# A change to a kernel

A Trainium2 kernel in raw Bass. Each change is traced through the code before it is run; then its result is given, and at the end why.

## The inputs

From the reference program:

~~~python
kernel_name = 'mk_flamingo_gated_d4_seqx_r4_3e9163'
~~~

The reference program's inputs, by name, type and shape:

~~~text
x: float32 [4, 512, 256]
ctx_1024: float32 [4, 64, 256]
mask_BxSxS2_bk1: bool [4, 512, 64]
mask_BxS_ik1: int32 [4, 512]
g_xattn: float32 [4]
g_ffn: float32 [4]
L0_xattn_Wq: float32 [256, 1024]
L0_xattn_Wk: float32 [256, 1024]
L0_xattn_Wv: float32 [256, 1024]
L0_xattn_Wo: float32 [1024, 256]
L0_xattn_bo: float32 [256]
L0_ffn_clip_x: float32 [1]
L0_ffn_clip_down: float32 [1]
L0_ffn_w_gate: float32 [704, 256]
L0_ffn_w_up: float32 [704, 256]
L0_ffn_w_down: float32 [256, 704]
L1_xattn_Wq: float32 [256, 256]
L1_xattn_bq: float32 [256]
L1_xattn_Wk: float32 [256, 256]
L1_xattn_bk: float32 [256]
L1_xattn_Wv: float32 [256, 256]
L1_xattn_bv: float32 [256]
L1_ffn_gate_w: float32 [8, 256]
L1_ffn_lb_bias: float32 [8]
L1_ffn_w1: float32 [8, 256, 256]
L1_ffn_w2: float32 [8, 256, 256]
L1_ffn_cfc: float32 [256, 256]
L1_ffn_cproj: float32 [256, 256]
L2_xattn_Wq: float32 [256, 256]
L2_xattn_bq: float32 [256]
L2_xattn_Wk: float32 [256, 256]
L2_xattn_bk: float32 [256]
L2_xattn_Wv: float32 [256, 256]
L2_xattn_bv: float32 [256]
L2_xattn_Wfc: float32 [256, 256]
L2_xattn_bfc: float32 [256]
L2_ffn_w_gate: float32 [256, 8]
L2_ffn_w_expert: float32 [256, 256]
L2_ffn_b_expert: float32 [256]
L3_xattn_ln_l_w: float32 [256]
L3_xattn_ln_l_b: float32 [256]
L3_xattn_ln_c_w: float32 [256]
L3_xattn_ln_c_b: float32 [256]
L3_xattn_Wq: float32 [256, 1024]
L3_xattn_Wkv: float32 [256, 2048]
L3_xattn_Wo: float32 [1024, 256]
L3_xattn_bo: float32 [256]
L3_ffn_router_w: float32 [256, 8]
L3_ffn_w1: float32 [8, 256, 256]
L3_ffn_w2: float32 [8, 256, 256]
L3_ffn_shared_gate_up: float32 [256, 512]
L3_ffn_shared_down: float32 [256, 256]
L3_ffn_shared_gate_w: float32 [256, 1]
~~~

## The kernel

This version passes the check below. Parts that the changes do not touch are left out, as marked.

~~~python
from contextlib import ExitStack
import numpy as np
import concourse.bass as bass
from concourse import mybir
ALU = mybir.AluOpType
ACT = mybir.ActivationFunctionType
AX = mybir.AxisListType
F32 = mybir.dt.float32
F32R = mybir.dt.float32r
BF16 = mybir.dt.bfloat16
# ... lines 11 to 16 stand in the diff
KD = D // P
NB, S = 4, 512
TB = S // P
NT = NB * TB
C = 64
NC_ = NB * C
H, DH = 16, 64
INNER = H * DH
MI = INNER // P
FQ = 704
NFQ = (FQ + P - 1) // P
RFQ = FQ - (NFQ - 1) * P
NE = 8
CAP = 100
EPS = 1e-5
QMAX = 127.0
MAGIC = 1.5 * 2.0 ** 23
FMAX = float(np.finfo(np.float32).max)
ROW = D + 2
REGION = NT * P
NSLOT = NE * REGION
NPAIR = 20
NJ = 2 * NPAIR
PRE = {"pt": [2 + 2 + 4, 17 - 2, 2, 0, 2, -2, 0, 0], "sh": [20, 6, 0, 0, 0, 0, 0, 0],
       "o": [0] * 8, "ln": [1, 0, 0, 0, 0, 0, 0, 0]}
PER = {"pt": [10, 0, 3 + 4, 4, 3, 4, 10, 4], "sh": [4, 0, 1, 1, 1, 0, 4, 2],
       "o": [4, 2, 2, 2, 2, 2, 4, 2], "ln": [1, 0, 1, 1, 1, 1, 1, 1]}
def start_of(pipe, stage):
    return sum(PRE[pipe][s] + NB * PER[pipe][s] for s in range(stage))
def wq_fills(stage):
    return start_of("pt", stage) + (2 if stage == 0 else 0)
class Block:
    def __init__(self, u, i=None):
        self.u, self.i = u, i
    def scaled(self, k, plus=0):
        return self.u * k + plus if self.i is None else self.i * (2 * k) + (self.u * k + plus)
    def fill(self, pipe, stage, k=0):
        first = start_of(pipe, stage) + PRE[pipe][stage] + k
        return self.scaled(PER[pipe][stage], first), (first + self.u * PER[pipe][stage]) % 2
def layers_kernel(nc, I, out):
    ctx = ExitStack()
    with ctx:
        def sb(name, shape, dt=F32):
            return ctx.enter_context(nc.sbuf_tensor(name, shape, dt))
        def sem(name):
            return ctx.enter_context(nc.semaphore(name))
        x = sb("x", [P, NT * D])
        xn = sb("xn", [P, TB * D])
        xnT = sb("xnT", [P, 2, KD, S])
        ctxT = sb("ctxT", [P, KD, NC_])
        ctxnT = sb("ctxnT", [P, KD, NC_])
        mask = sb("mask", [P, NT, C], U8)
        work = sb("work", [P, 4096])
        with nc.sbuf_tensor("area1", [P, 16384], F32) as area1, nc.sbuf_tensor("area2", [P, 12288], F32) as area2, \
                nc.sbuf_tensor("area3", [P, 9216], F32) as area3:
            pass
        wA = sb("wA", [P, 2, 4096], F32R)
        sA = sb("sA", [P, 2, 512], F32R)
        sb("pad1", [P, 1536])
        xnTR = sb("xnTR", [P, 2, 2, KD * S], F32R)
        sB = sb("sB", [P, 2, 512], F32R)
        sb("pad2", [P, 512 + 4096])
        hidR = sb("hidR", [P, 2, 2, 2 * S], F32R)
# ... lines 80 to 98 left out
        rowm = sb("rowm", [P, NT], I32)
        rowf = sb("rowf", [P, NT])
        gw = sb("gw", [P, 3, KD, NE + 1])
        stats = sb("stats", [P, TB, 6])
        mv = sb("mv", [P, NT, 2])
        mvb = sb("mvb", [P, TB, 2])
        var = sb("var", [P, NT])
        rstd = sb("rstd", [P, NT])
        minush = sb("minush", [P, NT])
        lat = sb("lat", [P, NT])
        mx = sb("mx", [P, 2, H])
        sm = sb("sm", [P, 2, H])
        rsm = sb("rsm", [P, 2, H])
        nmx = sb("nmx", [P, TB])
        lg = sb("lg", [P, TB, NE + 1])
        lb = sb("lb", [P, TB, NE])
        v8 = sb("v8", [P, TB, NE])
        i8 = sb("i8", [P, TB, NE], U32)
        i8f = sb("i8f", [P, TB, 2])
        oh = sb("oh", [P, TB, NE])
        oh2 = sb("oh2", [P, TB, NE])
        ohb = sb("ohb", [P, TB, NE], BF16)
        th = sb("th", [P, TB, NE + 1])
        ws = sb("ws", [P, TB, NE])
        sr = sb("sr", [P, 4, TB])
        cnt = sb("cnt", [P, (TB + 1) * NE])
        base = sb("base", [P, NE])
        qs = sb("qs", [P, 16])
        qw = sb("qw", [P, 4, NFQ])
        qd = sb("qd", [P, 4, KD])
        xmm = sb("xmm", [P, 2, NT])
        wK = sb("wK", [P, NT, 2])
        dest = sb("dest", [P, 2, 2 * TB], U32)
        destf = sb("destf", [P, TB, 2])
        tok2 = sb("tok2", [P, NT])
        pcol = sb("pcol", [P, 1])
        iotaj = sb("iotaj", [P, NJ])
        dump0 = sb("dump0", [P, NJ])
        back_f = sb("back_f", [P, 2, 2])
        hmax = sb("hmax", [P, NB * NFQ])
        pt = [ctx.enter_context(nc.psum_tensor(f"pt{i}", [P, 512], F32)) for i in range(2)]
        sh = [ctx.enter_context(nc.psum_tensor(f"sh{i}", [P, 1024], F32)) for i in range(2)]
        ob = [ctx.enter_context(nc.psum_tensor(f"ob{i}", [P, 512], F32)) for i in range(2)]
        gu = [(sh[0][:, 0:512], sh[0][:, 512:1024]), (sh[1][:, 0:512], sh[1][:, 512:1024]),
              (ob[0][:, :], ob[1][:, :]), (pt[0][:, :], pt[1][:, :])]
        xin = work[:, 0:2 * D]
        prob = [work[:, i * 1024:(i + 1) * 1024] for i in range(2)]
        probT = work[:, 2048:3072]
        gate_t = [work[:, i * S:(i + 1) * S] for i in range(4)]
        up_s = [work[:, 2048 + i * S:2048 + (i + 1) * S] for i in range(4)]
        hq = [work[:, i * 2048:i * 2048 + NFQ * S // 2].bitcast(BF16) for i in range(2)]
        keysA = area1[:, 0:8192]
        valsO = area1[:, 8192:16384]
        wq16, wk16, wv16, wo16 = (area2[:, i * 2048:(i + 1) * 2048] for i in range(4))
        kT16 = work[:, 0:2048]
        vD16 = area2[:, 8192:12288].rearrange("p (m b j c) -> p m b j c", m=MI, b=NB, j=2)
        wqT16 = work[:, 2048:4096]
        xn_all = area1[:, 0:4096]
        hall = area1[:, 4096:16384].rearrange("p (f t) -> p f t", f=NFQ)
        qnat = area3[:, 0:NFQ * D * 2 + KD * FQ]
        qint = area3[:, 4608:6912].bitcast(BF16)
        wgT = area3[:, 0:NFQ * P].bitcast(BF16).rearrange("p (k f) -> p k f", k=KD)
        wuT = area3[:, NFQ * P:2 * NFQ * P].bitcast(BF16).rearrange("p (k f) -> p k f", k=KD)
        wdT = area3[:, 2 * NFQ * P:3 * NFQ * P].bitcast(BF16).rearrange("p (f d) -> p f d", f=NFQ)
# ... lines 163 to 168 stand in the diff
                self.kT, self.wT, self.bq, self.A, self.cb, self.V, self.Vt = kT, wT, bq, A, cb, V, Vt
        xn_done = area1[:, 0:4096]
        fold2 = Fold(kT=xn_done[:, 0:512], wT=[xn_done[:, 512:1024]], bq=xn_done[:, 1024:1280],
                     A=area3[:, 8192:8704], cb=area3[:, 8704:8960], V=area2[:, 8192:9216])
        fold4 = Fold(wT=[xn_done[:, 1280 + i * 512:1792 + i * 512] for i in range(3)], kT=xn_done[:, 2816:3328],
                     Vt=xn_done[:, 3328:3840], bq=xn_done[:, 3840:4096],
                     A=area2[:, 9216:9728], cb=area2[:, 11776:12032], V=area2[:, 10240:11264])
        folds = {2: fold2, 4: fold4}
        nat1, nat2 = area2[:, 0:4096], area2[:, 4096:8192]
        natc = area1[:, 8192:9216]
        wexp = area2[:, 11264:11776]
        wv6, wo6 = area1[:, 12800:14848], area2[:, 4096:6144]
        vD6 = area3[:, 0:4096].rearrange("p (m b j c) -> p m b j c", m=MI, b=NB, j=2)
        kT6, wqT6 = area3[:, 4096:6144], area3[:, 6144:8192]
        NFOLD, KEYS6 = 44, 28
        stage5_folds = ((22, 25, 28), (28, 32, 34), (34, 38, 40), (40, 44, 44))
        raw1, raw2 = area2[:, 0:4096], area2[:, 8192:12288]
        gup, down = area2[:, 0:1024], area2[:, 1024:1536]
        cfcT, cprojT = area1[:, 14848:15360], area3[:, 8192:8704]
        xg = nc.dram_tensor("xg", [NSLOT * ROW], F32).ap()
        xg_rows = xg.rearrange("(r c) -> r c", c=ROW)
        yt = nc.dram_tensor("yt", [2 * NT * P + NJ * P, D], F32).ap()
        sorted_x = work[:, 0:8 * ROW].rearrange("p (i q c) -> p i q c", i=4, q=2)
        hpair = [work[:, 2064 + i * 512:2576 + i * 512] for i in range(2)]
        wide = [work[:, 3088 + i * 320:3408 + i * 320].rearrange("p (j e) -> p j e", e=NE) for i in range(2)]
        ej, valid, dump, rowi, woff, back_to = (work[:, 3728 + i * NJ:3728 + (i + 1) * NJ] for i in range(6))
        rowi, woff, back_to = rowi.bitcast(I32), woff.bitcast(I32), back_to.bitcast(U32)
        back_row = work[:, 3968:4048].rearrange("p (r j) -> p r j", r=2)
        per_e = work[:, 4048:4080].rearrange("p (r e) -> p r e", r=4)
        upto = wide[1][:, NE:2 * NE, :]
        sgw = work[:, 4080:4096]
        ypair = [xn[:, i * 512:(i + 1) * 512] for i in range(2)]
        shid = [area2[:, 6144 + i * 1024:7168 + i * 1024] for i in range(2)]
        y_of = [area1[:, i * 2048:(i + 1) * 2048] for i in range(NB)]
        row_parts = {3: ((area2, 0), (area2, 1032), (area2, 2064), (area1, 12800)),
                     7: ((area2, 1536), (area2, 2568), (area2, 3600), (area2, 4632))}
        EARLY = 2
        T7 = [area3[:, 8192:9216].rearrange("p (k t) -> p k t", k=KD), shid[1].rearrange("p (k t) -> p k t", k=KD),
              xnT[:, start_of("ln", 6) % 2 ^ 1], xnT[:, start_of("ln", 6) % 2]]
        shared_order = {3: (0, 1, 2, 3), 7: (1, 0, 2, 3)}
        def xn_rows(stage, u):
            a, o = row_parts[stage][u]
            return a[:, o:o + TB * ROW].rearrange("p (j c) -> p j c", c=ROW)
        def xn_tiles(stage, b):
            nxt, u = (stage, b.u + 1) if b.u + 1 < NB else (stage + 1, 0)
            if nxt in row_parts:
                return lambda j: xn_rows(nxt, u)[:, j, 0:D]
            return lambda j: xn[:, j * D:(j + 1) * D]
        def half_pair(w, g=0):
            return w[:, 0, g * 512:(g + 1) * 512], w[:, 1, g * 512:(g + 1) * 512]
        split2 = [half_pair(w, g) for w in (wA, wB) for g in range(NE)]
        nat12 = [nat[:, g * 512:(g + 1) * 512] for nat in (nat1, nat2) for g in range(NE)]
        moved_T = [area1[:, 9216 + i * 512:9728 + i * 512] for i in range(2)]
        split7 = [(half_pair(wA, g), raw2[:, g * 512:(g + 1) * 512]) for g in range(NE)]
        in_ctx, in_x, in_small, in_wk, in_wv, in_wq, in_wo, in_n, in_c, in_wexp, in_w6, in_w7, in_s7 = map(
            sem, "in_ctx in_x in_small in_wk in_wv in_wq in_wo in_n in_c in_wexp in_w6 in_w7 in_s7".split())
        const_made = sem("const_made")
        pool_step = sem("pool_step")
        gates_ready = sem("gates_ready")
        pt_full, pt_moved = sem("pt_full"), sem("pt_moved")
# ... lines 229 to 257 left out
        x_clip, h_clip, x_int, hq_ready = map(sem, "x_clip h_clip x_int hq_ready".split())
# ... lines 259 to 264 left out
        def fills67():
# ... lines 266 to 274 left out
            for t in range(NT):
# ... lines 276 to 290 left out
        straight = [Block(u) for u in range(NB)]
# ... lines 292 to 296 left out
        def _(sp):
# ... lines 298 to 311 left out
            load(x[:, :].rearrange("p (t d) -> p t d", t=NT),
# ... lines 313 to 342 left out
            for e in range(NE):
                sp.dma_start(xg[e * NT * P * D:(e + 1) * NT * P * D],
                             I["x"].rearrange("b t d -> (b t d)")).then_inc(xg_filled, 16)
            sp.dma_start(xg[NSLOT * D:NSLOT * ROW], I["x"].rearrange("b t d -> (b t d)")[0:2 * NSLOT]).then_inc(xg_filled, 16)
            def moe(stage):
# ... lines 348 to 368 left out
                for b in range(NB):
                    sp.dma_start(y_of[b].rearrange("p (t c) -> p t c", t=TB),
                                 yt[b * 2 * S:(b + 1) * 2 * S, :].rearrange("(t p w) d -> p t (w d)", p=P, w=2)).then_inc(
# ... lines 372 to 392 left out
        def _(pool):
# ... lines 394 to 406 left out
            for t, step, base0, mult in ((iota8, 1, 0, 0), (iotaj, 1, 0, 0), (dump0, P, 2 * NT * P, 1),
# ... lines 408 to 410 left out
            def rsqrt(n, given):
                pool.tensor_tensor(rstd[:, n], var[:, n], minush[:, n], ALU.pow).then_inc(given, 1)
# ... lines 413 to 422 left out
            def to_int(a, o, inv):
                pool.tensor_scalar(a, a, inv, QMAX, ALU.mult, ALU.min)
                pool.drain()
                pool.tensor_scalar(a, a, -QMAX - 1.0, MAGIC, ALU.max, ALU.add)
                pool.drain()
                pool.tensor_scalar(o, a, MAGIC, None, ALU.subtract).then_inc(q_int, 1)
# ... lines 429 to 439 left out
            def largest(k):
                pool.wait_ge(q_amax, k + 1)
                pool.partition_all_reduce(qs[:, k + 2:k + 3], qs[:, k:k + 1], P, RMAX).then_inc(q_top, 1)
            largest(0)
            pool.memset(hmax[:, :], 0.0).then_inc(gu_taken, 4)
            def gate_up(b):
                for f in range(NFQ):
# ... lines 447 to 449 left out
                    pool.tensor_tensor(hall[0:r, f, bass.ds(b.scaled(S), S)], gate_t[slot][0:r, :],
# ... lines 451 to 481 left out
            pool.memset(area3[:, 0:4096], 0.0).then_inc(v_zeroed, 1)
# ... lines 483 to 486 left out
            for b in range(NB):
                n = slice(b * TB, (b + 1) * TB)
                pool.wait_ge(ln_var, 6 * NB + b + 1)
                pool.tensor_tensor(rstd[:, n], var[:, n], minush[:, n], ALU.pow)
                pool.drain()
                pool.tensor_tensor(lat[:, n], rstd[:, n], rstd[:, n], ALU.mult)
# ... lines 493 to 499 left out
                pool.tensor_tensor(rstd[:, n], rstd[:, n], lat[:, n], ALU.mult).then_inc(ln_rstd, 1)
# ... lines 501 to 515 left out
        def _(pe):
# ... lines 517 to 700 left out
            def attend1(stage):
# ... lines 702 to 730 left out
                for b in straight:
# ... lines 732 to 746 left out
                    for pair in range(2):
                        m, oslot = b.fill("o", stage, pair)
                        o_slot(m)
                        for q in range(2):
                            j = 2 * pair + q
                            mm = pe.matmul(ob[oslot][:, q * D:(q + 1) * D],
                                           probT[0:C, (b.u % 2) * S + j * P:(b.u % 2) * S + (j + 1) * P],
# ... lines 754 to 817 left out
            def moe(stage, r, width):
                w_up, w_back = (wA, wB) if stage == 3 else (wB, wA)
                def shared_up(b, parts=range(PER["sh"][stage])):
                    xT = [T(stage, Block(shared_order[stage][b.u]))[:, k, :] for k in range(KD)]
                    for f in parts:
                        n, slot = b.fill("sh", stage, f)
                        sh_slot(n)
                        for g in range(2):
# ... lines 826 to 829 left out
                            mm = product(sh[slot][:, g * S:(g + 1) * S], lhs, xT)
                        mm.then_inc(sh_full, 1)
                def shared_back(b):
                    w = cprojT if stage == 3 else down
                    pe.wait_ge(sh_taken, b.fill("sh", stage, PER["sh"][stage] - 1)[0] + 1)
                    for pair in range(2):
                        n, slot = b.fill("o", stage, pair)
                        o_slot(n)
                        for q in range(2):
                            j = 2 * pair + q
                            mm = product(ob[slot][:, q * D:(q + 1) * D],
                                         [shid[b.u % 2][:, f * S + j * P:f * S + (j + 1) * P] for f in range(2)],
# ... lines 842 to 973 left out
            for b in range(NB):
                pe.wait_ge(x_int, b + 1)
                transposes(n, n % 2, [((P, k * S + j * P, k * S + (j + 1) * P),
                                       xqi[:, (b % 2) * 1024 + j * D + k * P:(b % 2) * 1024 + j * D + (k + 1) * P])
# ... lines 978 to 980 left out
            def gate_up(b):
                for f in range(NFQ):
                    pe.wait_ge(gu_half, b.scaled(NFQ, f + 1))
                    for w, wT in ((0, wgT), (1, wuT)):
                        mm = product(gu[(b.u * NFQ + f) % 4][w], [wT[:, k, f * P:(f + 1) * P] for k in range(KD)],
                                     [xqT[:, k, bass.ds(b.scaled(S), S)] for k in range(KD)])
# ... lines 987 to 999 left out
            for b in straight:
                pe.wait_ge(hq_ready, b.u + 1)
                for pair in range(2):
                    n, slot = b.fill("o", 1, pair)
                    o_slot(n)
                    for q in range(2):
                        j = 2 * pair + q
                        for f in range(NFQ):
                            r = RFQ if f == NFQ - 1 else P
                            mm = pe.matmul(ob[slot][:, q * D:(q + 1) * D],
                                           hq[b.u % 2][0:r, f * S + j * P:f * S + (j + 1) * P],
# ... lines 1011 to 1045 left out
        def _(act):
            def full(n):
                act.wait_ge(pt_full, n + 1)
            def move(n, slot, dst, r=P, cols_=512, cast=None):
                full(n)
                src = pt[slot][:, :] if cast is None else pt[slot][:, :].bitcast(cast)
                act.copy(dst, src[0:r, 0:cols_]).then_inc(pt_moved, 1)
            def norm_move(stage, b, k0, to_stage=None):
                par = b.fill("ln", stage)[1]
                for k in range(KD):
                    n, slot = b.fill("pt", stage, k0 + k)
                    full(n)
                    if (to_stage or stage) == 6:
                        act.activation(xnT[:, par, k, :], pt[slot][:, :], ACT.Identity, bias=cols[:, 12 + k:13 + k],
                                       scale=cols[:, 10 + k:11 + k]).then_inc(pt_moved, 1)
                    else:
                        act.copy(xnT[:, par, k, :], pt[slot][:, :]).then_inc(pt_moved, 1)
# ... lines 1063 to 1065 left out
            def fold16(stage):
                n0 = start_of("sh", stage)
                for e in range(4):
                    act.wait_ge(sh_full, n0 + e + 1)
                    src = sh[(n0 + e) % 2][:, 0:512]
                    if e < 2:
                        act.activation(kT16[:, e * 1024:e * 1024 + 512], src, ACT.Copy, scale=DH ** -0.5).then_inc(sh_half, 1)
                    else:
                        for j in range(2):
                            a = act.copy(vD16[64 * j:64 * j + 64, 4 * e - 8:4 * e - 6, :, j, :],
# ... lines 1076 to 1080 left out
                for m in range(MI):
                    n = n0 + 4 + m
                    act.wait_ge(sh_full, n + 1)
                    act.copy(keysA.rearrange("p (kb h c) -> p kb h c", kb=KD * NB, h=H)[:, :, 2 * m, :],
                             sh[n % 2][:, 0:512].rearrange("p (kb c) -> p kb c", c=C)).then_inc(sh_half, 1)
                if stage == 0:
# ... lines 1087 to 1090 left out
                    act.copy(qs[:, 14:16], clips[:, :]).then_inc(gates_ready, 1)
                for m in range(MI):
# ... lines 1093 to 1095 left out
                    if m == 0:
                        act.copy(dst, sh[n % 2][:, 0:512]).then_inc(sh_half, 1)
                    else:
                        act.activation(dst, sh[n % 2][:, 0:512], ACT.Identity, bias=0.0,
                                       scale=gates[:, stage // 2:stage // 2 + 1]).then_inc(sh_half, 1)
            def attend16(stage):
# ... lines 1102 to 1108 left out
                for b in straight:
                    for j in range(TB):
                        i = b.u * TB + j
                        if i + 1 < NT:
# ... lines 1113 to 1124 left out
            def route_moves(names):
                for name in names:
                    n = fill7[name]
                    if name[0] == "norm6":
                        kind, u, k = name
                        full(n)
                        act.activation(xnT[:, ln7[kind, u] % 2 if u < 3 else (ln7["norm6", 1]) % 2, k, :], pt[n % 2][:, :], ACT.Identity,
                                       bias=cols[:, 12 + k:13 + k], scale=cols[:, 10 + k:11 + k]).then_inc(pt_moved, 1)
                    elif name[0] == "norm7":
                        move(n, n % 2, T7[name[1]][:, name[2], :])
                    elif name[0] == "logits":
# ... lines 1136 to 1139 left out
                        act.copy(lg[:, :, :], src)
# ... lines 1141 to 1146 left out
            def fold_moves(first, last):
                for u in range(first, last):
# ... lines 1149 to 1154 left out
                    if u < 4:
                        a = act.activation(kT6[:, u * 512:(u + 1) * 512], src, ACT.Copy, scale=DH ** -0.5)
                    elif u < 8:
                        a = act.copy(wqT6[:, (u - 4) * 512:(u - 3) * 512], src)
                    elif u < 12:
                        for j in range(2):
                            a = act.copy(vD6[64 * j:64 * j + 64, 2 * (u - 8):2 * (u - 7), :, j, :],
                                         src[64 * j:64 * j + 64, :].rearrange("p (m b c) -> p m b c", m=2, b=NB))
                    elif u < KEYS6:
                        a = act.activation(valsO[:, (u - 12) * 512:(u - 11) * 512], src, ACT.Identity, bias=0.0,
                                           scale=gates[:, 3:4])
                    else:
                        h = u - KEYS6
                        src = sh[h // 2 % 2][:, (h % 2) * 512:(h % 2 + 1) * 512]
                        a = act.copy(keysA.rearrange("p (kb h c) -> p kb h c", kb=KD * NB, h=H)[:, :, h, :],
                                     src.rearrange("p (kb c) -> p kb c", c=C))
                    a.then_inc(f_taken, 1)
            def attend1(stage):
                def exps(u):
                    act.wait_ge(shifted[stage], u + 1)
                    for j in range(TB):
                        p = prob[u % 2][:, j * C:(j + 1) * C]
                        a = act.activation(p, p, ACT.Exp, bias=mx[:, u % 2, j:j + 1], scale=-1.0,
                                           accum_out=sm[:, u % 2, j:j + 1])
                    a.then_inc(exped[stage], 1)
                def weights(b, which):
                    for q in which if stage == 2 else ():
# ... lines 1182 to 1186 left out
                        act.copy(split2[g][0], pt[slot][:, :])
                        act.copy(moved_T[g % 2], pt[slot][:, :]).then_inc(pt_moved, 1)
# ... lines 1189 to 1196 left out
                for b in straight:
                    n, slot = b.fill("pt", stage, 0)
                    move(n, slot, probT[0:C, (b.u % 2) * S:(b.u % 2) * S + S], r=C)
# ... lines 1200 to 1211 left out
            def moe(stage, width):
                def shared_act(b, parts=range(PER["sh"][stage])):
                    for f in parts:
# ... lines 1215 to 1220 left out
                        else:
                            act.activation(hpair[f], sh[slot][:, 0:S], ACT.Tanh, scale=0.5).then_inc(gate_act, 1)
                if stage == 7:
# ... lines 1224 to 1230 left out
                    for dst, src in split7:
                        act.copy(dst[0], src).then_inc(w_hi, 1)
                for b in straight if stage == 3 else ():
# ... lines 1234 to 1238 left out
                    act.copy(lg[:, :, 0:width], src)
                    act.activation(th[:, :, 0:NE], src, ACT.Tanh, scale=0.5).then_inc(pt_moved, 1)
                    if b.u < EARLY:
                        shared_act(b)
                    n, slot = b.fill("pt", stage, 1)
                    move(n, slot, cnt[:, :], cols_=(TB + 1) * NE)
                    if b.u + 1 < NB:
                        norm_move(stage, b, 2)
                shared_act(straight[EARLY])
                for i in range(NPAIR + 3):
                    if i < NPAIR:
                        act.wait_ge(xT_full[stage], i + 1)
                        if i >= 2:
                            act.wait_ge(up_full[stage], i - 1)
                        act.copy(xnTR[:, 0, 0, (i % 2) * 512:(i % 2 + 1) * 512], pt[i % 2][:, :]).then_inc(xT_hi[stage], 1)
                    if 1 <= i < NPAIR + 1:
                        m = i - 1
                        act.wait_ge(up_full[stage], m + 1)
                        if m >= 2:
                            act.wait_ge(hT_full[stage], m - 1)
                        act.activation(hpair[m % 2], sh[0][:, (m % 2) * 512:(m % 2 + 1) * 512],
                                       ACT.Relu if stage == 3 else ACT.Tanh, scale=1.0 if stage == 3 else 0.5
                                       ).then_inc(t_ready[stage], 1)
                    if 2 <= i < NPAIR + 2:
                        m = i - 2
                        act.wait_ge(hT_full[stage], m + 1)
                        if m >= 2:
                            act.wait_ge(y_full[stage], m - 1)
                        act.copy(hidR[:, 0, 0, (m % 2) * 512:(m % 2 + 1) * 512], sh[1][:, (m % 2) * 512:(m % 2 + 1) * 512]).then_inc(hT_hi[stage], 1)
                    if 3 <= i:
                        m = i - 3
                        act.wait_ge(y_full[stage], m + 1)
                        if m >= 2:
                            act.wait_ge(returned[stage][m % 2], 32 * (m // 2))
                        act.copy(ypair[m % 2], ob[m % 2][:, :]).then_inc(y_moved[stage], 1)
                shared_act(straight[-1])
                if stage == 3:
                    norm_move(stage, straight[-1], 2)
            full(0)
            act.copy(ctxT[:, :, :].rearrange("p k c -> p (k c)"), pt[0][:, :]).then_inc(pt_moved, 1)
            act.wait_ge(in_ctx, 48)
            full(1)
            for k in range(KD):
                a = act.activation(ctxnT[:, k, :], pt[1][:, k * NC_:(k + 1) * NC_], ACT.Identity,
                                   bias=cols2[:, 2 + k:3 + k], scale=cols2[:, k:k + 1])
            a.then_inc(pt_moved, 1)
            fold16(0)
            first_norm_move(6, 0)
            attend16(0)
            n = start_of("pt", 1) - 2
            for w, wT in ((0, wgT), (1, wuT)):
                for k in range(KD):
                    move(n, n % 2, wT[:, k, 0:FQ], cols_=FQ, cast=BF16)
                    n += 1
            move(n, n % 2, wdT[:, 0:4, :].rearrange("p f d -> p (f d)"), cols_=4 * D, cast=BF16)
            n += 1
            full(n)
            act.copy(wdT[:, 4, :], pt[n % 2][:, :].bitcast(BF16)[:, 0:D])
            act.copy(wdT[0:RFQ, 5, :], pt[n % 2][:, :].bitcast(BF16)[0:RFQ, D:2 * D]).then_inc(pt_moved, 1)
            n += 1
            move(n, n % 2, sdb, cols_=D)
            n += 1
            def x_integers(b):
# ... lines 1302 to 1309 stand in the diff
                full(n + b)
                act.copy(xqT[:, :, b * S:(b + 1) * S],
                         pt[(n + b) % 2][:, :].bitcast(BF16).rearrange("p (k t) -> p k t", k=KD)).then_inc(pt_moved, 1)
                if b + 2 < NB:
                    x_integers(b + 2)
            act.wait_ge(q_scaled, 1)
            def gate_tanh(b):
                for f in range(NFQ):
                    slot = (b.u * NFQ + f) % 4
                    r = RFQ if f == NFQ - 1 else P
                    act.wait_ge(gu_full, b.scaled(NFQ, f + 1))
                    act.wait_ge(gu_taken, b.scaled(NFQ, f + 1))
                    act.activation(gate_t[slot][0:r, :], gu[slot][0][0:r, :], ACT.Tanh, scale=qw[0:r, 0, f:f + 1])
                    act.activation(up_s[slot][0:r, :], gu[slot][1][0:r, :], ACT.Identity, bias=0.0,
                                   scale=qw[0:r, 2, f:f + 1]).then_inc(act_done[1], 1)
            blocks_of(act, gate_tanh)
            n = start_of("pt", 2) - 6
            move(n, n % 2, fold2.wT[0])
            for b in range(NB):
                if b == 2:
                    for q in range(3):
                        move(n + 1 + q, (n + 1 + q) % 2, fold4.wT[q])
# ... lines 1332 to 1339 stand in the diff
            attend1(4)
            for b in straight:
                n, slot = b.fill("pt", 5, 0)
                full(n)
                act.copy(lg[:, :, 0:NE], pt[slot][:, 0:TB * NE].rearrange("p (j e) -> p j e", j=TB)).then_inc(pt_moved, 1)
                act.wait_ge(router_in, b.u + 1)
                act.activation(ws[:, :, :], ws[:, :, :], ACT.Exp).then_inc(router_act, 1)
                fold_moves(*stage5_folds[b.u][0:2])
                norm_move(5, b, 1, 6 if b.u == NB - 1 else 5)
                n, slot = b.fill("pt", 5, 3)
                move(n, slot, cnt[:, :], cols_=(TB + 1) * NE)
                fold_moves(*stage5_folds[b.u][1:3])
            attend16(6)
            moe(7, NE + 1)
        @block.vector
        def _(dve):
            def tiles_of(b, t, k):
                return bass.ds(b.scaled(TB * k, t * k), k)
            def norm_stats(b, tile=None, tiles=TB, signal=None):
                dve.drain()
                for j in range(tiles):
                    dve.bn_stats(stats[:, j, :], tile(j) if tile else xt(b, j))
                dve.drain()
                for j in range(tiles):
                    dve.bn_aggr(mvb[:, j, :], stats[:, j, :])
                dve.drain()
                n = bass.ds(b.scaled(TB), tiles)
                dve.tensor_copy(mv[:, n, :], mvb[:, 0:tiles, :])
                dve.tensor_scalar(var[:, n], mvb[:, 0:tiles, 1], EPS, None, ALU.add).then_inc(signal or ln_var, 1)
            def apply_norm(dst, src, b, tiles):
                for j in range(tiles):
                    n = tiles_of(b, j, 1)
                    ins = dve.tensor_scalar(dst(j), src(j), mv[:, n, 0], rstd[:, n], ALU.subtract, ALU.mult)
                return ins
            def xn_tile(j):
                return xn[:, j * D:(j + 1) * D]
            class Wrapped:
                def __init__(self, b):
                    self.b = b
                def scaled(self, k, plus=0):
                    if self.b.i is None or self.b.u == 0:
                        return Block((self.b.u + 1) % NB, self.b.i).scaled(k, plus)
                    return self.b.i * (-2 * k) + (2 * k + plus)
            def norm_next(stage, b, free):
                nxt = Wrapped(b)
                dve.wait_ge(ln_rstd, b.scaled(1, stage * NB + 2))
                dve.wait_ge(pt_full, free)
                apply_norm(xn_tiles(stage, b) if b.i is None else xn_tile, lambda j: x[:, tiles_of(nxt, j, D)], nxt,
                           TB).then_inc(ln_done, 1)
            def xn_free(stage, b, k):
                per = PER["pt"][stage]
                if b.i is None and b.u == 0:
                    return start_of("pt", stage) + min(PRE["pt"][stage], 0)
                return b.scaled(per, start_of("pt", stage) + PRE["pt"][stage] - per + k + 1)
            def add(b, stage, k, tiles, weight=None, of=None):
                n, slot = b.fill("o", stage, k)
                of = of or b
                dve.wait_ge(o_full, n + 1)
                for q, j in enumerate(tiles):
                    o = ob[slot][:, q * D:(q + 1) * D]
                    if weight is None:
# ... lines 1401 to 1404 left out
            def fold16(stage, bias, between={}):
# ... lines 1406 to 1433 left out
                for m in range(MI):
# ... lines 1435 to 1438 left out
                    if m == 0:
# ... lines 1440 to 1442 left out
                        dve.tensor_tensor(v0, v0, bias[0:64, :].unsqueeze(1).broadcast_to([64, NB, D]), ALU.add)
# ... lines 1444 to 1458 left out
            def attend16(stage):
# ... lines 1460 to 1481 left out
                def norm6(u):
# ... lines 1483 to 1485 left out
                    apply_norm(xn_tile, lambda j: x[:, (u * TB + j) * D:(u * TB + j + 1) * D], Block(u), TB).then_inc(ln_done, 1)
# ... lines 1487 to 1504 left out
                for b in straight:
                    for j in range(TB):
                        i = b.u * TB + j
                        if i + 1 < NT:
# ... lines 1509 to 1516 left out
                        if i + 1 < NT:
# ... lines 1518 to 1565 left out
            def fold1(stage, part):
# ... lines 1567 to 1583 left out
                if part == 1:
                    dve.wait_ge(sh_full, n + 2)
                    bias = (bv1 if stage == 2 else bfc2)[0:C, :].unsqueeze(1).broadcast_to([C, 2, D])
                    for h in range(2):
                        dve.tensor_tensor(F.V[0:C, h * 512:(h + 1) * 512].rearrange("p (b d) -> p b d", b=2),
                                          sh[(n + 1) % 2][0:C, h * 512:(h + 1) * 512].rearrange("p (b d) -> p b d", b=2),
                                          bias, ALU.add)
# ... lines 1591 to 1645 left out
            def norm7(u):
# ... lines 1647 to 1649 left out
                apply_norm(lambda j: xn_rows(7, u)[:, j, 0:D], lambda j: x[:, (u * TB + j) * D:(u * TB + j + 1) * D],
# ... lines 1651 to 1705 left out
            def moe(stage):
                gate = gates[:, 5:6] if stage == 3 else gates[:, 7:8]
                def shared_hidden(b):
                    for f in range(2):
# ... lines 1710 to 1712 left out
                        dve.scalar_tensor_tensor(r, r, 1.0, sh[slot][:, 0:S], ALU.add, ALU.mult)
                        dve.drain()
                        dve.tensor_tensor(shid[b.u % 2][:, f * S:(f + 1) * S], sh[slot][:, S:2 * S], r,
                                          ALU.mult).then_inc(sh_taken, 1)
                def table():
# ... lines 1718 to 1730 left out
                    dve.tensor_scalar(nblk, nblk, MAGIC, None, ALU.add)
                    dve.drain()
                    dve.tensor_scalar(nblk, nblk, MAGIC, None, ALU.subtract)
# ... lines 1734 to 1815 left out
                        dve.wait_ge(fetched[stage][i % 4], 32 * (i // 4 + 1))
                        e2 = slice(2 * i, 2 * i + 2)
                        f = back_f[:, i % 2, :]
                        dve.tensor_tensor(f, sorted_x[:, i % 4, :, D + 1], ej[:, e2], ALU.not_equal)
                        dve.drain()
                        dve.tensor_tensor(f, f, sorted_x[:, i % 4, :, D], ALU.add)
                        dve.drain()
                        dve.tensor_tensor(f, f, valid[:, e2], ALU.mult)
                        dve.drain()
                        dve.tensor_tensor(back_to[:, e2], f, dump[:, e2], ALU.add).then_inc(idx_ready[stage], 1)
                    if 2 <= i < NPAIR + 2:
                        m = i - 2
                        dve.wait_ge(hT_hi[stage], m + 1)
                        dve.tensor_tensor(hidR[:, 0, 1, (m % 2) * 512:(m % 2 + 1) * 512], sh[1][:, (m % 2) * 512:(m % 2 + 1) * 512],
                                          hidR[:, 0, 0, (m % 2) * 512:(m % 2 + 1) * 512].bitcast(F32), ALU.subtract).then_inc(hT_lo[stage], 1)
                if stage == 7:
                    shared_hidden(straight[-1])
                shared_sums(straight[-1])
                for b in straight[:NB if stage == 7 else NB - 1]:
                    combine(stage, b)
            dve.wait_ge(in_ctx, 48)
            norm_stats(Block(0), lambda j: xin[:, j * D:(j + 1) * D], 2, c_var)
            dve.wait_ge(c_rstd, 1)
            apply_norm(xn_tile, lambda j: xin[:, j * D:(j + 1) * D], Block(0), 2).then_inc(c_done, 1)
            def first_stats(b):
                dve.wait_ge(in_x, 16)
                norm_stats(b)
            def first_norm():
                dve.wait_ge(ln_rstd, 1)
                dve.wait_ge(pt_full, 2)
                apply_norm(xn_tile, lambda j: xt(straight[0], j), straight[0], TB).then_inc(ln_done, 1)
            def row_max(w):
                if w == 0:
                    dve.wait_ge(in_n, 16 * 5)
                    dve.memset(qw[:, :, :], 1.0)
                    dve.drain()
                if w < 2:
                    a = qnat[:, w * NFQ * D:(w + 1) * NFQ * D].rearrange("p (c n) -> p c n", c=NFQ)
                    dve.tensor_reduce(qw[:, 2 * w, 0:NFQ - 1], a[:, 0:NFQ - 1, :], AX.X, ALU.max, apply_absolute_value=True)
                    dve.tensor_reduce(qw[0:RFQ, 2 * w, NFQ - 1:NFQ], a[0:RFQ, NFQ - 1, :], AX.X, ALU.max,
                                      apply_absolute_value=True)
                else:
                    dve.tensor_reduce(qd[:, 0, :], qnat[:, 2 * NFQ * D:2 * NFQ * D + KD * FQ].rearrange("p (k n) -> p k n", k=KD),
                                      AX.X, ALU.max, apply_absolute_value=True)
            def weight_scales():
                dve.drain()
                for a in (qw[:, 0, :], qw[:, 2, :], qd[:, 0, :]):
                    dve.tensor_scalar(a, a, 1.0 / QMAX, None, ALU.mult)
                dve.drain()
                for w in range(2):
                    dve.reciprocal(qw[:, 2 * w + 1, :], qw[:, 2 * w, :])
                dve.reciprocal(qd[:, 1, :], qd[:, 0, :]).then_inc(q_inv, 1)
            def row_masks():
                dve.wait_ge(in_small, 16 * 24)
                dve.tensor_copy(rowf[:, :], rowm[:, :])
                dve.drain()
                dve.tensor_scalar(rowf[:, :], rowf[:, :], 0.0, None, ALU.not_equal)
                dve.wait_ge(gates_ready, 1)
            fold16(0, bo0, {5: lambda: first_stats(straight[0]), 8: lambda: first_stats(straight[1]), 9: first_norm,
                            10: row_masks, 13: lambda: first_stats(straight[2]), 14: lambda: row_max(0),
# ... lines 1876 to 1883 stand in the diff
            ins.then_inc(q_diag, 1)
            dve.memset(hall[:, NFQ - 1, :], 0.0)
            dve.wait_ge(ln_rstd, 2 * NB)
            dve.drain()
            for k in range(2):
                dve.tensor_tensor(xmm[:, k, :], xmm[:, k, :], mv[:, :, 0], ALU.subtract)
            dve.drain()
            for k in range(2):
                dve.tensor_tensor(xmm[:, k, :], xmm[:, k, :], rstd[:, :], ALU.mult)
# ... lines 1893 to 1900 stand in the diff
                dve.drain()
                dve.tensor_tensor(qs[:, 8 + k:9 + k], qs[:, 8 + k:9 + k], qs[:, 2 + k:3 + k], ALU.mult)
                dve.drain()
                dve.tensor_scalar(qs[:, 4 + k:5 + k], qs[:, 8 + k:9 + k], 1.0 / QMAX, None, ALU.mult)
# ... lines 1905 to 1914 stand in the diff
            dve.drain()
            dve.tensor_tensor(qw[:, 2, :], qw[:, 0, :], qw[:, 2, :], ALU.mult).then_inc(q_scaled, 1)
            dve.drain()
            dve.memset(qs[:, 12:13], 0.0).then_inc(gu_half, 4)
            dve.wait_ge(q_int, 14)
# ... lines 1920 to 1927 stand in the diff
                    dve.wait_ge(gu_taken, b.scaled(NFQ, 4 + f + 1))
                    dve.tensor_reduce(hmax[:, bass.ds(b.scaled(NFQ, f), 1)], hall[:, f, bass.ds(b.scaled(S), S)], AX.X,
                                      ALU.max, apply_absolute_value=True)
                for n in range(2 * NFQ):
                    b, f = Block(n // NFQ, i), n % NFQ
                    r = RFQ if f == NFQ - 1 else P
                    dve.wait_ge(act_done[1], b.scaled(NFQ, f + 1))
                    t = gate_t[n % 4][0:r, :]
                    dve.scalar_tensor_tensor(t, t, 1.0, gu[n % 4][0][0:r, :], ALU.add, ALU.mult).then_inc(gu_half, 1)
                    if n >= 4:
                        magnitude(n - 4)
                for n in range(2 * NFQ - 4, 2 * NFQ):
                    magnitude(n)
            dve.drain()
            dve.tensor_reduce(qs[:, 1:2], hmax[:, :], AX.X, ALU.max).then_inc(q_amax, 1)
            fold1(2, 0)
            scale_of(1)
            dve.wait_ge(pt_moved, start_of("pt", 1) + 5)
# ... lines 1946 to 1952 stand in the diff
                    dve.wait_ge(o_full, n + 1)
                    y = xn[:, pair * 512:(pair + 1) * 512]
                    dve.tensor_tensor(y.rearrange("p (q d) -> p q d", q=2),
                                      ob[slot][:, :].rearrange("p (q d) -> p q d", q=2),
                                      sdb.unsqueeze(1).broadcast_to([P, 2, D]), ALU.mult)
                    dve.drain()
                    xx = x[:, (b.u * TB + 2 * pair) * D:(b.u * TB + 2 * pair + 2) * D]
                    dve.tensor_tensor(xx, xx, y, ALU.add).then_inc(o_added, 1)
                    dve.drain()
            quantise(0)
            fold1(2, 1)
            quantise(1)
            fold1(2, 2)
            for b in straight:
                back(b)
                if b.u + 2 < NB:
                    quantise(b.u + 2)
                norm_stats(b)
                if b.u == 1 or b.u == 2:
                    fold1(4, b.u - 1)
            norm_next(1, straight[-1], start_of("pt", 2) - 2)
            fold1(4, 2)
            attend1(2)
            moe(3)
            attend1(4)
            dve.memset(base[:, :], 0.0)
            def route5(b):
                norm_next(5, b, xn_free(5, b, 2))
                dve.wait_ge(pt_moved, b.fill("pt", 5, 0)[0] + 1)
                softmax_shift(lg)
                places(lg, 1)
                dve.tensor_copy(ohb[:, :, :], oh[:, :, :]).then_inc(hot_ready[5], 1)
                softmax_probs(b.scaled(1, 1))
                dve.tensor_reduce(sr[:, 3, :], ws[:, :, :], AX.X, ALU.max)
                dve.wait_ge(pt_moved, b.fill("pt", 5, 3)[0] + 1)
                c3 = cnt[:, 0:TB * NE].rearrange("p (j e) -> p j e", j=TB)
                dve.tensor_tensor(c3, c3, base[:, :].unsqueeze(1).broadcast_to([P, TB, NE]), ALU.add)
                dve.drain()
                dve.tensor_tensor(c3, c3, oh[:, :, :], ALU.mult)
                dve.tensor_tensor(base[:, :], base[:, :], cnt[:, TB * NE:(TB + 1) * NE], ALU.add)
                dve.drain()
                dve.tensor_reduce(sr[:, 0, :], c3, AX.X, ALU.add)
                dve.drain()
                dve.tensor_scalar(sr[:, 1, :], sr[:, 0, :], float(CAP), gates[:, 6:7], ALU.is_le, ALU.mult)
                dve.drain()
                dve.tensor_tensor(sr[:, 2, :], sr[:, 1, :], sr[:, 3, :], ALU.mult)
                dve.drain()
                for pair in range(2):
                    n, slot = b.fill("o", 5, pair)
                    dve.wait_ge(o_full, n + 1)
                    for q in range(2):
                        j = 2 * pair + q
                        ins = dve.scalar_tensor_tensor(xt(b, j), ob[slot][:, q * D:(q + 1) * D], sr[:, 2, j:j + 1],
                                                       xt(b, j), ALU.mult, ALU.add)
                    ins.then_inc(o_added, 1)
            for b in straight:
                route5(b)
                norm_stats(b)
            v0 = valsO[0:64, 0:NB * D].rearrange("p (b d) -> p b d", b=NB)
            dve.wait_ge(f_taken, NFOLD)
# ... lines 2013 to 2017 left out
def kernel(**inputs):
# ... lines 2019 to 2028 left out
    out = nc.dram_tensor("out_0", (NB, S, D), F32, kind="ExternalOutput").ap()
# ... lines 2030 to 2032 left out
~~~

## The check

Each version is built for the chip and then run in the instruction-level simulator with its race detector on. The run must end, and the outputs must be finite and agree with the reference within bounds. A version can fail by a data race, a semaphore race, a deadlock, NaN or inf, wrong values, a read of memory that it has not written, or a refusal by the build. The simulator fills memory that was never written with NaN and refuses most reads of bytes that still belong to an earlier tile. The race detector takes semaphore waits and drains, with what follows from them, as order. Queue order serves between TensorE's matmuls and transposes, except in the row-tile case below; on another engine it does not order a compute instruction's write after an earlier compute instruction's read, whatever the distance. It also counts as data races, when nothing orders them, two engines on one PSUM bank and 32-partition quadrant, reads included; two matmuls from different row tiles of one tiling mode into one bank and quadrant; and two Pool instructions in which different Q7 cores both read or both write the same 16 partitions, the cores being counted from each operand's start partition. A wait on an engine's compute instruction covers its earlier compute instructions. Most reads of SBUF or PSUM bytes last written under another tensor's name are refused, padding included.

## Change 1, to the kernel above

~~~diff
--- before.py
+++ after.py
@@ -11,6 +11,7 @@
 U32 = mybir.dt.uint32
 I32 = mybir.dt.int32
 U8 = mybir.dt.uint8
+I8 = mybir.dt.int8
 RMAX = bass.bass_isa.ReduceOp.max
 P = 128
 D = 256
@@ -163,6 +164,8 @@
         sdb = area3[:, 2304:2560]
         xqT = area3[:, 6912:8960].bitcast(BF16).rearrange("p (k t) -> p k t", k=KD)
         xqi = work[:, 0:2048].bitcast(BF16)
+        x8 = area1[:, 0:1024].bitcast(I8)
+        h8 = [area1[:, 1024 + i * 768:1792 + i * 768].bitcast(I8) for i in range(2)]
         w1h = [area2[:, 8192 + i * 512:8704 + i * 512] for i in range(7)]
         class Fold:
             def __init__(self, kT, wT, bq, A, cb, V, Vt=None):
@@ -1302,8 +1305,8 @@
                 act.wait_ge(x_clip, b + 1)
                 if b >= 2:
                     act.wait_ge(pt_full, n + b - 1)
-                act.activation(xqi[:, (b % 2) * 1024:(b % 2) * 1024 + 1024], xn_all[:, b * TB * D:(b + 1) * TB * D],
-                               ACT.Copy, bias=-MAGIC).then_inc(x_int, 1)
+                act.copy(xqi[:, (b % 2) * 1024:(b % 2) * 1024 + 1024],
+                         x8[:, b * TB * D:(b + 1) * TB * D]).then_inc(x_int, 1)
             x_integers(0)
             x_integers(1)
             for b in range(NB):
@@ -1332,8 +1335,7 @@
                 act.wait_ge(h_clip, b + 1)
                 if b >= 2:
                     act.wait_ge(o_full, straight[b - 2].fill("o", 1, 1)[0] + 1)
-                act.activation(hq[b % 2].rearrange("p (f t) -> p f t", f=NFQ), hall[:, :, b * S:(b + 1) * S],
-                               ACT.Copy, bias=-MAGIC).then_inc(hq_ready, 1)
+                act.copy(hq[b % 2], h8[b % 2]).then_inc(hq_ready, 1)
             first_norm_move(start_of("pt", 2) - 2, (start_of("ln", 2) - 1) % 2)
             attend1(2)
             moe(3, NE)
@@ -1876,8 +1878,6 @@
                             15: lambda: row_max(1), 16: lambda: row_max(2), 17: weight_scales,
                             18: lambda: first_stats(straight[3])})
             attend16(0)
-            def xna(j):
-                return xn_all[:, j * D:(j + 1) * D]
             dve.wait_ge(pt_full, start_of("pt", 1) - 2)
             for h in range(KD):
                 ins = dve.tensor_scalar(xn[:, h * P:(h + 1) * P], ident[:, :], qd[:, 0, h:h + 1], None, ALU.mult)
@@ -1893,8 +1893,6 @@
             dve.drain()
             dve.tensor_reduce(qs[:, 0:1], xmm[:, :, :].rearrange("p k t -> p (k t)"), AX.X, ALU.max,
                               apply_absolute_value=True).then_inc(q_amax, 1)
-            apply_norm(xna, lambda j: x[:, j * D:(j + 1) * D], straight[0], NT)
-            dve.drain()
             def scale_of(k):
                 dve.wait_ge(q_top, k + 1)
                 dve.tensor_scalar(qs[:, 8 + k:9 + k], qs[:, 14 + k:15 + k], 0.5, 0.5, ALU.mult, ALU.add)
@@ -1905,10 +1903,6 @@
                 dve.drain()
                 dve.reciprocal(qs[:, 6 + k:7 + k], qs[:, 4 + k:5 + k])
                 dve.drain()
-            def clip(a, inverse):
-                dve.tensor_scalar(a, a, inverse, MAGIC, ALU.mult, ALU.add)
-                dve.drain()
-                return dve.tensor_scalar(a, a, MAGIC - QMAX - 1.0, MAGIC + QMAX, ALU.max, ALU.min)
             scale_of(0)
             dve.tensor_scalar(qw[:, 0, :], qw[:, 0, :], qs[:, 4:5], 0.5, ALU.mult, ALU.mult)
             dve.tensor_scalar(qw[:, 2, :], qw[:, 2, :], qs[:, 4:5], None, ALU.mult)
@@ -1920,8 +1914,11 @@
             for wT in (wgT, wuT):
                 dve.memset(wT[:, :, FQ:NFQ * P], 0.0)
             dve.drain()
+            dve.tensor_scalar(rstd[:, :], rstd[:, :], qs[:, 6:7], None, ALU.mult)
+            dve.drain()
             for b in range(NB):
-                clip(xn_all[:, b * TB * D:(b + 1) * TB * D], qs[:, 6:7]).then_inc(x_clip, 1)
+                apply_norm(lambda j: x8[:, (b * TB + j) * D:(b * TB + j + 1) * D],
+                           lambda j: x[:, (b * TB + j) * D:(b * TB + j + 1) * D], straight[b], TB).then_inc(x_clip, 1)
             with dve.Fori(0, NB // 2) as i:
                 def magnitude(n):
                     b, f = Block(n // NFQ, i), n % NFQ
@@ -1946,7 +1943,10 @@
             dve.tensor_scalar(sdb, sdb, qs[:, 5:6], gates[:, 4:5], ALU.mult, ALU.mult).then_inc(q_scaled, 1)
             dve.drain()
             def quantise(b):
-                clip(hall[:, :, b * S:(b + 1) * S], qs[:, 7:8]).then_inc(h_clip, 1)
+                if b >= 2:
+                    dve.wait_ge(hq_ready, b - 1)
+                dve.tensor_scalar(h8[b % 2].rearrange("p (f t) -> p f t", f=NFQ), hall[:, :, b * S:(b + 1) * S], qs[:, 7:8], None,
+                                  ALU.mult).then_inc(h_clip, 1)
             def back(b):
                 for pair in range(2):
                     n, slot = b.fill("o", 1, pair)
~~~

### Trace

1. The diff, hunk by hunk.
   - A name `I8` is added.
   - `x8` (int8 view of `area1[:, 0:1024]`) and `h8[0..1]` (int8 views of `area1`) are added.
   - ACT `x_integers` reads `x8` instead of `xn_all` and drops the bias of -MAGIC.
   - The ACT stage-1 hidden copy reads `h8[b % 2]` instead of `hall`.
   - `xna`, the whole-x `apply_norm` into `xn_all` and `clip` go.
   - DVE multiplies `rstd` by `qs[:, 6:7]`. `apply_norm` then writes `x8` per block and increments `x_clip`.
   - `quantise(b)` now waits `hq_ready` at b - 1 for b >= 2, writes `h8[b % 2]` and increments `h_clip`.

2. Sizes.
   - `x8` is 1024 fp32 words, or 4096 int8 elements. NT * D = 16 * 256 = 4096, so the last slice is 3840:4096 and fits.
   - `h8` is 768 words, or 3072 int8 elements. NFQ * S = 6 * 512 = 3072, which matches both the (f t) rearrange and `hq` (1536 words as bf16, 3072 elements).
   - In words of `area1`, `h8[0]` is 1024:1792 and `h8[1]` is 1792:2560. `hall` starts at 4096, so the source and destination of `quantise` are disjoint.
   - Nothing grows in SBUF, because all of these are views.

3. Is `x8` written before ACT reads it? `apply_norm(...).then_inc(x_clip, 1)` signals on the last of four tiles, and a wait on an engine's compute instruction covers its earlier compute instructions. ACT waits `x_clip >= b + 1` and reads `b*1024:(b+1)*1024`, the same elements. The four blocks do not overlap. The operands are SBUF ones with start addresses that suit one byte. This pair closes.

4. Is the `rstd` rewrite safe? The earlier reader is `xmm * rstd`, followed by several drains on DVE. The multiply is followed by `dve.drain()` before `apply_norm` reads it. `qs[:, 6:7]` comes from the reciprocal in `scale_of(0)`, which is drained. The next normal use of `rstd` follows `norm_stats` and a fresh Pool pow, which the `ln_var` and `ln_rstd` counts order. The value (x - mean) * (rstd * inv) is the old one up to rounding. The magnitude is at most about 127 from the amax scale when the clip is near one. The result depends on int8 conversion rounding to nearest and, with a smaller clip, saturating, and the Trainium skill does not say that it does. This stays a minor uncertainty.

5. Who else owns words 0:4096 of `area1` at this time? The code says `xn_done = area1[:, 0:4096]` and cuts it for the folds:
   - `fold2.kT` is 0:512, `fold2.wT[0]` is 512:1024 and `fold2.bq` is 1024:1280.
   - `fold4.wT[i]` is 1280 + 512i to 1792 + 512i, so 1280:1792, 1792:2304 and 2304:2816.
   - `fold4.kT` is 2816:3328 and the rest lies above it.

   Before the change these words were dead once `x_integers(3)` had read `xn_all`, because the hidden quantisation ran in place in `hall`. Now `h8` lives in the same words during the fold work.

6. `x8` against the fold buffers. ACT writes `fold2.wT[0]` at 512:1024 only after the gate loop, and its `full(n)` follows PE transposes that waited on `x_int`. The `x8` reads are complete by then. DVE's `fold1(2, 0)` also comes after the gate loop, which depended on those transposes. No conflict comes from `x8`.

7. `h8[0]` against `fold2.bq`. `fold1(2, 0)` stands before `quantise(0)`, and `quantise(0)` writes 1024:1792, which includes 1024:1280. If part 0 forms `bq`, it can be destroyed before use. Lines 1567 to 1583 and 1591 to 1645 are left out, so which part writes and reads `bq` is not visible. This remains possible but not established.

8. `h8` against `fold4.wT`, whose writer is printed. The ACT loop over b runs as follows.
   - b = 0: wait `h_clip >= 1`, copy `h8[0]` to `hq[0]`, `hq_ready` = 1.
   - b = 1: wait `h_clip >= 2`, copy `h8[1]` to `hq[1]`, `hq_ready` = 2.
   - b = 2: first `move(n + 1 + q, ..., fold4.wT[q])` for q = 0, 1, 2, writing 1280:2816. Only afterwards come the wait `h_clip >= 3`, the `o_full` wait and the copy of `h8[0]`.
   - b = 3: wait `h_clip >= 4`, copy `h8[1]`.

   The DVE side runs `quantise(0)`, `fold1(2, 1)`, `quantise(1)`, `fold1(2, 2)`, `back(0)`. Then `quantise(2)` waits `hq_ready >= 1` and writes 1024:1792. `norm_stats`, `back(1)` and `quantise(3)` follow, where `quantise(3)` waits `hq_ready >= 2` and writes 1792:2560.

9. Does anything order `quantise(2)` against the move of `fold4.wT[0]`? The overlap is 1280:1792, 512 words on all partitions.
   - `quantise(2)` waits `hq_ready >= 1`, which is ACT's b = 0 copy and sits before the moves. `back(0)` waits `o_full` for block 0, which needs only `hq_ready >= 1` on PE. Neither covers a move made after the b = 1 copy.
   - In the other direction, the move waits only `pt_full` for its transposes. ACT waits `h_clip >= 3`, the signal of `quantise(2)`, after the moves.
   - PE's lines around the fold transposes and DVE's `fold1` bodies are partly left out, so an indirect order through them cannot be excluded. No printed wait forms one.

10. Would an indirect order rescue the values? If the move comes first, `quantise(2)` puts int8 hidden values over `fold4.wT[0]`. DVE's `fold1(4, 0)` starts only at b.u == 1, after both `quantise(2)` and `quantise(3)`. If the quantise comes first, the move overwrites block 2's hidden integers before ACT copies them at b = 2. Both orders lose live data unless PE consumed `wT` in the short gap between them, and then a second write race with PE's read would need its own wait, which is not printed.

11. `quantise(3)` writes 1792:2560 over `fold4.wT[1]` and the first half of `fold4.wT[2]`. Its wait `hq_ready >= 2` is met by the b = 1 copy, issued before the moves, so it does not cover them either. This is the same fault in a second place, again DVE writing against ACT writing.

12. Is the reuse of `h8` itself guarded? `quantise(2)` waits `hq_ready >= 1` and `quantise(3)` waits 2. These match the reads of `h8[0]` and `h8[1]` exactly, so that pair is sound. Every `h_clip` and `hq_ready` wait has its increment, so no deadlock arises from the new wait: `hq_ready` = 2 needs only `quantise(1)`.

13. Weighing. The clear fault is the aliasing of `h8` with `fold4.wT`, where DVE and ACT write the same `area1` words with no printed wait between them. The race detector should meet this during stage 1. Wrong values are the runner-up, through the lost fold weights, `fold2.bq` or an int8 conversion unlike the old clip, if hidden waits happen to order the writes. The forecast is a data race.

Verdict before the run: it fails with a data race (chance of passing: 5 in 100).

### Result

The version failed with a data race.

~~~text
RaceCondition: Single-core race (core 0)
WRITE(area1) without proper synchronization with prior op READ(area1) which is PE instruction #659, but this WRITE is only synchronized with PE instructions through #646.
Prior Instruction I-2545 :  PE Matmult out=[dt.float32@sh0_set+512:[[1024, 128], [1, 256]]] in=[dt.float32@area1_set:[[16384, 128], [1, 256]], dt.float32@area1_set+1024:[[16384, 128], [1, 128]]] start_tensor_calc=True stop_tensor_calc=False tile_size=(128, 128) tile_position=(0, 0) 
Current Instruction I-10481 : DVE TensorScalarPtr out=[dt.int8@area1_set+4096:[[65536, 128], [1, 3072]]] in=[dt.float32@area1_set+4096:[[16384, 128], [2048, 6], [1, 512]], dt.float32@qs_set+7:[[16, 128], [1, 1]]] op0=AluOpType.mult reverse0=False op1=AluOpType.bypass reverse1=False apply_transpose=False is_tensor_scalar_addr=False is_scalar_tensor_tensor=False is_tensor_tensor_scan=False negate_second_output=False  update:S[h_clip]++1
~~~

## Trying a fix

Step 7 names it: `quantise(0)` (int8 offset 4096, word 1024) overwrites `fold2.bq`, which PE #659 reads with `fold2.kT`; DVE is synchronized only through #646. Moving both `h8` buffers into dead `qint` words, `area3[:, 4608:6144]`, also removes the `fold4.wT` overlaps of steps 8 to 11.

~~~diff
--- before.py
+++ after.py
@@ -166,5 +166,5 @@
         xqi = work[:, 0:2048].bitcast(BF16)
         x8 = area1[:, 0:1024].bitcast(I8)
-        h8 = [area1[:, 1024 + i * 768:1792 + i * 768].bitcast(I8) for i in range(2)]
+        h8 = [area3[:, 4608 + i * 768:5376 + i * 768].bitcast(I8) for i in range(2)]
         w1h = [area2[:, 8192 + i * 512:8704 + i * 512] for i in range(7)]
         class Fold:
~~~

No printed fold buffer lies in `area3[:, 4608:6144]`. The weight transposes out of `qint` precede the gate loop, which DVE follows through `act_done[1]`. Later writers such as `kT6` come after the block outputs, which need `hq_ready`. SBUF does not grow. The remaining risks are an unprinted early writer of these words and int8 conversion that rounds or saturates differently from `clip`; passing is more likely than not. Chance of passing: 77 in 100.

The patched version passed the check.

The pass confirms that the patch cures the race, in the simulator only, as it was not run on a chip. The whole change is kept and no wait is added. "No printed fold buffer lies in `area3[:, 4608:6144]`" is false: `kT6`, `area3[:, 4096:6144]`, covers those words. The calls that fill it (`u < 4` in `fold_moves`) are left out, since the printed stage 5 calls begin at 22, so its order after the last read of `h8` rests on left-out lines. The PE lines that read `qint` are left out too; ACT's printed moves into `wgT`, `wuT` and `wdT`, which stand before its gate loop, fit the try's order.

## Why change 1 failed

The detector's rule in the check decides: semaphore waits and drains make order, and none before `quantise(0)` covers PE #659. The old `quantise` worked in place in `hall`, from word 4096 up, clear of the fold words.

A chip would be exposed too. The Trainium skill's "Trainium Architecture — The Big Picture" calls unsynchronised access to one memory by parallel engines a real hazard.

The trace in hindsight. The forecast was right, but by a wrong cause: the trace rested it on `fold4.wT`, while the message names PE's read of `fold2.bq`.

Step 7 had the real overlap and the right instruction, `quantise(0)`, but left it "possible but not established". It turned on left-out `fold1` and PE lines.

Step 13 picks the wrong pair for the reported race in "The clear fault is the aliasing of `h8` with `fold4.wT`, where DVE and ACT write", and it lists `fold2.bq` only under wrong values. The reported pair is a DVE write after a PE read, at `quantise(0)`, before `quantise(2)` or `quantise(3)`.

Step 5's "dead" holds only for the old `xn_all` data: the folds used these words before the change too.

The `fold4.wT` overlaps recount correctly: 1280:1792, 1792:2304 and 2304:2560. No run showed whether they race. The patched version lacks them, because `h8` left `area1`.

The pass settles step 4's doubt on int8 conversion for the simulator and these inputs only.

To carry over. When an in-place step is given a new buffer inside a shared area, list every other view of those words that is live at that moment. For each write to the new buffer, the first included, find what orders it with the reads and writes of those other views; a guard on reuse of the new buffer need not cover them.
